# A change to a kernel

A Trainium2 kernel in Tile. Each change is traced through the code before it is run; then its result is given, and at the end why.

## The inputs

From the reference program:

~~~python
kernel_name = 'mk_gnn_ffn_d1_gnn_r8_b6500b'
def setup_inputs(seed: int=0):
    np.random.seed(seed)
    _w = jnp.asarray
    def _rec_inputs():
        import jax
        import jax.numpy as jnp
        _gk = jax.random.key(seed)
        x = -0.0002928 + 1 * jax.random.normal(jax.random.fold_in(_gk, 1), (2048, 256), jnp.float32)
        _s = jax.random.randint(jax.random.fold_in(_gk, 2), (32768,), 0, 2048, jnp.int32)
        _d = jax.random.randint(jax.random.fold_in(_gk, 3), (32768,), 0, 2048, jnp.int32)
        _loop = jnp.arange(2048, dtype=jnp.int32)
        src = jnp.concatenate([_s, _d, _loop])
        dst = jnp.concatenate([_d, _s, _loop])
        _o = jnp.argsort(dst, stable=True)
        src = src[_o]
        dst = dst[_o]
        edge_weight = 0.000469736 + 0.999927 * jax.random.normal(jax.random.fold_in(_gk, 12), (67584,), jnp.float32)
        node_vec1 = jax.random.uniform(jax.random.fold_in(_gk, 13), (2048, 1), jnp.float32, 0.0, 1)
        return (x, src, dst, edge_weight, node_vec1)
    x, src, dst, edge_weight, node_vec1 = _rec_inputs()
    def _L0_gnn_setup():
        import jax, jax.numpy as jnp
        import numpy as np
        IN_FEATURES = 2048
        OUT_FEATURES = 2048
        NNZ = 125000
        BATCH = 256
        key = jax.random.key(seed)
        k1, k2, k3 = jax.random.split(key, 3)
        x = jax.random.normal(k1, (IN_FEATURES, BATCH), dtype=jnp.float32)
        values = jax.random.normal(k2, (NNZ,), dtype=jnp.float32)
        indices = jax.random.randint(k3, (2, NNZ), 0, OUT_FEATURES, dtype=jnp.int64)
        bias = jnp.zeros((OUT_FEATURES, 1), dtype=jnp.float32)
        return {'x': x, 'values': values, 'indices': indices, 'bias': bias}
    _L0_gnn_all = _L0_gnn_setup()
    _L0_gnn_in = {k: v for k, v in _L0_gnn_all.items() if k in ()}
    del _L0_gnn_all
    def _L0_ffn_setup():
        import jax, jax.numpy as jnp
        import numpy as np
        TOP_K = 2
        LN_EPS = 1e-05
        key = jax.random.key(seed)
        ks = jax.random.split(key, 8)
        B, S, D, E, H = (16, 1024, 256, 8, 1024)
        x = jax.random.normal(ks[0], (B, S, D), dtype=jnp.float32)
        Wr = jax.random.normal(ks[1], (D, E), dtype=jnp.float32) * 0.1
        br = jnp.zeros((E,), dtype=jnp.float32)
        ln_g = jnp.ones((E, D), dtype=jnp.float32)
        ln_b = jnp.zeros((E, D), dtype=jnp.float32)
        W1 = jax.random.normal(ks[2], (E, D, H), dtype=jnp.float32) * (1.0 / np.sqrt(D))
        b1 = jnp.zeros((E, H), dtype=jnp.float32)
        W2 = jax.random.normal(ks[3], (E, H, D), dtype=jnp.float32) * (1.0 / np.sqrt(H))
        b2 = jnp.zeros((E, D), dtype=jnp.float32)
        return {'x': x, 'Wr': Wr, 'br': br, 'ln_g': ln_g, 'ln_b': ln_b, 'W1': W1, 'b1': b1, 'W2': W2, 'b2': b2}
    _L0_ffn_all = _L0_ffn_setup()
    _L0_ffn_in = {k: v for k, v in _L0_ffn_all.items() if k in ('Wr', 'br', 'ln_g', 'ln_b', 'W1', 'b1', 'W2', 'b2')}
    del _L0_ffn_all
    return {'x': x, 'src': src, 'dst': dst, 'edge_weight': edge_weight, 'node_vec1': node_vec1, 'L0_ffn_Wr': _L0_ffn_in['Wr'], 'L0_ffn_br': _L0_ffn_in['br'], 'L0_ffn_ln_g': _L0_ffn_in['ln_g'], 'L0_ffn_ln_b': _L0_ffn_in['ln_b'], 'L0_ffn_W1': _L0_ffn_in['W1'], 'L0_ffn_b1': _L0_ffn_in['b1'], 'L0_ffn_W2': _L0_ffn_in['W2'], 'L0_ffn_b2': _L0_ffn_in['b2']}
~~~

## The kernel

This version passes the check below. Parts that the changes do not touch are left out, as marked.

~~~python
from contextlib import ExitStack
import concourse.bass as bass
import concourse.tile as tile
from concourse import mybir
from concourse._compat import with_exitstack
from concourse.bass import ds
from concourse.masks import make_identity
F32 = mybir.dt.float32
BF16 = mybir.dt.bfloat16
F16 = mybir.dt.float16
I32 = mybir.dt.int32
AF = mybir.ActivationFunctionType
OP = mybir.AluOpType
# ... lines 14 to 19 stand in the diff
def kernel_body(
    ctx: ExitStack,
    tc: tile.TileContext,
    x: bass.AP,
    src: bass.AP,
    dst: bass.AP,
    edge_weight: bass.AP,
    node_vec1: bass.AP,
    Wr: bass.AP,
    br: bass.AP,
    ln_g: bass.AP,
    ln_b: bass.AP,
    W1: bass.AP,
    b1: bass.AP,
    W2: bass.AP,
    b2: bass.AP,
    out: bass.AP,
):
    nc = tc.nc
    N, D = x.shape
    NE, _, H = W1.shape
    E = src.shape[0]
    NB = N // P
    EJ = E // P
    KD = D // P
    KH = H // P
    GC = 2
    NG = N // GC
    GQ = NG // P
    RK = NB * GC
# ... lines 50 to 56 stand in the diff
    NF = (2 * N // P + NE - 1) // TT
    NU = NF + NE
    DX = D + NE
    RW = D + 4
    AHEAD = 2
    EARLY = 3
    consts = ctx.enter_context(tc.tile_pool(name="consts", bufs=1))
    small = ctx.enter_context(tc.tile_pool(name="small", bufs=2))
    dram = ctx.enter_context(tc.tile_pool(name="dram", bufs=1, space=DRAM))
    gnn = ctx.enter_context(ExitStack())
    xpool = gnn.enter_context(tc.tile_pool(name="xpool", bufs=1))
    first_i = xpool.tile([P, 1], I32, name="first_i")
    nc.sync.dma_start(first_i, dst.rearrange("(p j) -> p j", p=P)[:, 0:1])
    acc = consts.tile([P, NB, DX], F32, name="acc")
    xv = x.rearrange("(b p) d -> p b d", p=P)
    xn_sb = xpool.tile([P, NB, DX], F32, name="xn_sb")
    for q in range(4):
        s = slice(q * NB // 4, (q + 1) * NB // 4)
        (nc.sync, nc.scalar)[q % 2].dma_start(acc[:, s, :D], xv[:, s, :])
    nv_rows = small.tile([NB, P], F32, name="nv_rows", bufs=1)
    nc.sync.dma_start(nv_rows, node_vec1.rearrange("(b p) o -> b (p o)", p=P))
    b1_rows = small.tile([NE * KH, P], F32, name="b1_rows", bufs=1)
    nc.sync.dma_start(b1_rows, b1.rearrange("e (c p) -> (e c) p", p=P))
    g_rows = small.tile([NE * KD, P], F32, name="g_rows", bufs=1)
    nc.sync.dma_start(g_rows, ln_g.rearrange("e (k p) -> (e k) p", p=P))
    be_rows = small.tile([NE * KD, P], F32, name="be_rows", bufs=1)
    nc.sync.dma_start(be_rows, ln_b.rearrange("e (k p) -> (e k) p", p=P))
    wr_sb = consts.tile([P, KD, NE], F32, name="wr_sb")
    nc.scalar.dma_start(wr_sb, Wr.rearrange("(k p) e -> p k e", p=P))
    br_sb = consts.tile([P, NE], F32, name="br_sb")
    nc.scalar.dma_start(br_sb, bass.AP(tensor=br.tensor, offset=br.offset, ap=[[0, P], [1, NE]]))
    ident = consts.tile([P, P], F32, name="ident")
    make_identity(nc, ident)
    jp = consts.tile([P, P], I32, name="jp")
    nc.gpsimd.iota(jp, pattern=[[1, P]], base=0, channel_multiplier=-1)
    before = consts.tile([P, P], BF16, name="before")
    nc.vector.tensor_scalar(before, jp, 0.0, None, op0=OP.is_gt)
# ... lines 94 to 104 left out
    tok1 = consts.tile([P, NB, 4], F16, name="tok1")
    nc.gpsimd.iota(tok1, pattern=[[P, NB], [0, 4]], base=1, channel_multiplier=1,
                   allow_small_or_imprecise_dtypes=True)
    spare_r = consts.tile([P, TT], F32, name="spare_r")
    nc.gpsimd.iota(spare_r, pattern=[[P, TT]], base=N, channel_multiplier=1,
                   allow_small_or_imprecise_dtypes=True)
    seen = consts.tile([P, NE], F32, name="seen")
    nc.gpsimd.iota(seen, pattern=[[NB, NE]], base=0, channel_multiplier=0,
                   allow_small_or_imprecise_dtypes=True)
    lists = consts.tile([P, P], F32, name="lists")
    slot_e = consts.tile([P, NU], F32, name="slot_e")
    tile_0 = consts.tile([P, TT, NU], F32, name="tile_0")
    slot_i = consts.tile([1, NU + 2], I32, name="slot_i")
    xr_d = dram.tile([N + TS, RW], F32, name="xr_d")
    y_d = dram.tile([N + TS, D], F32, name="y_d")
    cols_d = dram.tile([NE, P, KH + 2 * KD], F32, name="cols_d")
    none = consts.tile([P, RW], F32, name="none")
    nc.vector.memset(none, 0.0)
    nc.vector.memset(none[:, D:D + 2], -1.0)
    iota_b = consts.tile([P, P], BF16, name="iota_b")
    nc.vector.tensor_copy(iota_b, iota_p)
    iota_h = consts.tile([P, P], F16, name="iota_h")
    nc.vector.tensor_copy(iota_h, iota_p)
    col0 = consts.tile([P, GQ], F32, name="col0")
    nc.gpsimd.iota(col0, pattern=[[GC * P, GQ]], base=0, channel_multiplier=GC,
                   allow_small_or_imprecise_dtypes=True)
    col16 = consts.tile([P, GQ], F32, name="col16")
    nc.vector.tensor_scalar(col16, col0, -float(NB), None, op0=OP.mult)
    colm = consts.tile([P, GQ], F32, name="colm")
    nc.vector.tensor_scalar(colm, col0, -1.0, -0.5, op0=OP.mult, op1=OP.add)
    colp = consts.tile([P, GQ], F32, name="colp")
# ... lines 136 to 147 stand in the diff
    used_q = find.tile([P, GQ], F32, name="used_q")
    blk = find.tile([P, GQ], F32, name="blk")
    blk_i = find.tile([P, GQ], I32, name="blk_i")
    mid = find.tile([P, GQ], F32, name="mid")
    at = find.tile([P, GQ], F32, name="at")
    at_i = find.tile([P, GQ], I32, name="at_i")
    def find_blocks(pf, q0, q1):
        less = find.tile([P, GQ, P], F32, name="less")
        l = less[:, q0:q1, :]
        nc.vector.tensor_tensor(l, pf[:, None, :].to_broadcast([P, q1 - q0, P]),
                                col0[:, q0:q1, None].to_broadcast([P, q1 - q0, P]), OP.is_lt)
        nc.vector.tensor_reduce(blk[:, q0:q1], l, AX.X, OP.add)
        nc.vector.tensor_scalar(blk[:, q0:q1], blk[:, q0:q1], -1.0, 0.0, op0=OP.add, op1=OP.max)
        nc.vector.tensor_copy(blk_i[:, q0:q1], blk[:, q0:q1])
        nc.vector.tensor_scalar(mid[:, q0:q1], blk[:, q0:q1], float(EJ), EJ / 2, op0=OP.mult,
                                op1=OP.add)
    def get_run(q):
        runs[q] = find.tile([P, EJ], I32, name="run", bufs=3)
        nc.gpsimd.indirect_dma_start(
            out=runs[q],
            out_offset=None,
            in_=dst.rearrange("(p j) -> p j", p=P),
            in_offset=bass.IndirectOffsetOnAxis(ap=blk_i[:, q:q + 1], axis=0),
        )
    nc.scalar.activation(find.tile([P, 1], F32, name="sign_0"), eps_sb, AF.Sign)
    def count_before(q):
# ... lines 174 to 207 stand in the diff
        cl = prep.tile([P, P], F32, name="cl")
        nc.scalar.activation(cl, d_i, AF.Identity, bias=col16[:, q:q + 1], scale=float(NB))
        b_i = prep.tile([P, P], I32, name="b_i")
        nc.vector.tensor_scalar(b_i, s_i, 7, None, op0=OP.arith_shift_right)
        f = prep.tile([P, 2, P], F32, name="f")
        nc.vector.scalar_tensor_tensor(f[:, 0, :], b_i, -float(P), s_i, op0=OP.mult, op1=OP.add)
# ... lines 214 to 228 stand in the diff
                             accum_out=used_q[:, q:q + 1])
# ... lines 230 to 262 stand in the diff
            pa = ps_a.tile([P, 4, P], F32, name="pa")
            for m in range(4):
# ... lines 265 to 284 stand in the diff
    ads, acs = {}, {}
    ET = mybir.EngineType
    ALL = {ET.DVE, ET.Pool, ET.PE, ET.Activation, ET.SP}
    with tc.manual_schedule(engines=ALL):
        first = find.tile([P, 1], F32, name="first")
        nc.vector.tensor_copy(first, first_i)
        diag = find.tile([P, P], F32, name="diag")
        nc.vector.tensor_scalar(diag, ident, first, None, op0=OP.mult)
        pf = ps_s.tile([P, 2, 512], F32, name="py1")[:, 0, :P]
        nc.tensor.matmul(pf, ones, diag, start=True, stop=True)
        find_blocks(pf, 0, 1)
        get_run(0)
        find_blocks(pf, 1, GQ)
        get_run(1)
        bn = small.tile([P, NB, 6], F32, name="bn", bufs=1)
# ... lines 300 to 351 stand in the diff
                rs = small.tile([P, NB], F32, name="rs", bufs=1)
                nc.vector.reciprocal(rs, sd)
                shift = small.tile([P, NB], F32, name="shift", bufs=1)
# ... lines 355 to 361 stand in the diff
                for rows in (b1_rows, g_rows, be_rows, nv_rows):
                    m = rows.shape[0]
                    nc.tensor.transpose(tr[:, o:o + m], rows, ident[:m, :m])
                    o += m
                for k in range(KD):
                    nc.tensor.matmul(tr[:, nt:nt + NE], ones, wr_sb[:, k, :], start=(k == 0),
                                     stop=(k == KD - 1))
                nc.scalar.copy(cols, tr[:, :nt])
                nv_c = cols[:, NE * (KH + 2 * KD):]
                by_e = consts.tile([P, NE, KH + 2 * KD], F32, name="by_e")
                o = 0
                for lo, m in ((0, KH), (KH, KD), (KH + KD, KD)):
                    nc.vector.tensor_copy(by_e[:, :, lo:lo + m],
                                          cols[:, o:o + NE * m].rearrange("p (e n) -> p e n", n=m))
                    o += NE * m
                nc.sync.dma_start(cols_d.rearrange("e p c -> p e c"), by_e)
                wc = consts.tile([P, KD, NE], F32, name="wc")
# ... lines 379 to 390 stand in the diff
                        nc.tensor.matmul(pl[:, 0, b * NE:(b + 1) * NE], xT[:, 2 * b + k, :],
# ... lines 392 to 399 stand in the diff
                    for k in range(KD):
                        nc.tensor.transpose(pt[:, 2 * b + k, :],
# ... lines 402 to 409 stand in the diff
                less_m = small.tile([P, NB], F32, name="less_m", bufs=1)
                nc.vector.scalar_tensor_tensor(less_m, mv[:, :, 0], -1.0, nv_c, op0=OP.mult,
                                               op1=OP.subtract)
                nc.vector.tensor_tensor(acc[:, :, D:], xn_sb[:, :, D:],
                                        sd[:, :, None].to_broadcast([P, NB, NE]), OP.mult)
                nc.sync.dma_start(xr_d[N:, :].rearrange("(t p) c -> p t c", p=P),
                                  none[:, None, :].to_broadcast([P, TT, RW]))
                nc.sync.dma_start(y_d[N:, :].rearrange("(t p) d -> p t d", p=P),
                                  none[:, None, :D].to_broadcast([P, TT, D]))
            if n == NH - 3:
# ... lines 420 to 426 stand in the diff
            add(*p)
        late = []
    edges.close()
    _, (n_used,) = nc.values_load_multi_w_load_instructions(
        used_i, min_val=0, max_val=E,
# ... lines 432 to 438 stand in the diff
        for b in range(NB):
            nc.vector.tensor_scalar(acc[:, b, :D], acc[:, b, :D], nv_c[:, b:b + 1], None,
# ... lines 441 to 448 stand in the diff
        ) as ps_any:
            off = anyp.tile([P, NB], F32, name="off", bufs=1)
            nc.gpsimd.iota(off, pattern=[[-P, NB]], base=0, channel_multiplier=0,
                           allow_small_or_imprecise_dtypes=True)
            with tc.For_i(0, E // P, 1) as t:
                cells = []
                for name, a, dt in (("s_t", src, I32), ("d_t", dst, I32),
                                    ("w_t", edge_weight, F32)):
                    cell = anyp.tile([P, 1], dt, name=name)
                    nc.sync.dma_start(cell, by_tile(a)[ds(t, 1)].rearrange("t p o -> (t p) o"))
                    cells.append(cell)
                s_t, d_t, w_t = cells
                g = anyp.tile([P, DX], F32, name="g")
                nc.gpsimd.indirect_dma_start(
                    out=g,
                    out_offset=None,
                    in_=xn_d[:, :],
                    in_offset=bass.IndirectOffsetOnAxis(ap=d_t, axis=0),
                )
                s_f = anyp.tile([P, 1], F32, name="s_f")
                nc.vector.tensor_copy(s_f, s_t)
                s_b = anyp.tile([P, NB], F32, name="s_b")
                nc.vector.tensor_scalar(s_b, off, s_f, None, op0=OP.add)
                for b in range(NB):
                    hot = anyp.tile([P, P], F32, name="hot")
                    nc.vector.tensor_scalar(hot, iota_p, s_b[:, b:b + 1], w_t, op0=OP.is_equal,
                                            op1=OP.mult)
                    ps = ps_any.tile([P, DX], F32, name="ps")
                    nc.tensor.matmul(ps, hot, g, start=True, stop=True)
                    nc.vector.tensor_add(acc[:, b, :], acc[:, b, :], ps)
    right = lambda name, bufs, **k: ctx.enter_context(
        tc.tile_pool(name=name, bufs=bufs, side="right", reuse_waits="tile", **k))
# ... lines 481 to 483 left out
    ps_x = ctx.enter_context(tc.tile_pool(name="ps_x", bufs=1, side="right", space=PSUM))
    ps_r = ctx.enter_context(tc.tile_pool(name="ps_r", bufs=1, side="right", space=PSUM))
    route_s = ctx.enter_context(ExitStack())
    route = route_s.enter_context(
        tc.tile_pool(name="route", bufs=2, side="right", reuse_waits="tile"))
# ... lines 489 to 503 left out
        def __init__(self, i, n, set_, to, head_, early=False):
            self.i, self.n, self.set, self.to, self.head, self.early = i, n, set_, to, head_, early
    sets = [new_set(wpool, i) for i in range(AHEAD + 1)]
    tos = [wpool.tile([P, TT], I32, name=f"to_i{i}") for i in range(AHEAD + 7)]
    heads = [new_head(wpool, i) for i in range(2)]
    LAST = 2
    FIRST = SURE - LAST
    numbers = list(range(FIRST - EARLY)) + list(range(SURE - EARLY, NF))
    numbers = list(range(EARLY)) + numbers
    whole = [Slot(k, TT, i % len(sets), i % (AHEAD + 2), i % 2, i < EARLY)
             for i, k in enumerate(numbers)]
# ... lines 515 to 517 left out
    with tc.manual_schedule(engines=ALL - {ET.Pool}):
# ... lines 519 to 521 left out
        squares = route.tile([P, NB], F32, name="squares", bufs=1)
# ... lines 523 to 528 left out
        def wide(s, t):
            return t[:, :, None].to_broadcast(s["full"])
# ... lines 531 to 535 left out
        def scales(s):
            b0 = s["b"]
# ... lines 538 to 540 left out
            nc.vector.tensor_mul(ms, less_m[:, b0:b0 + s["n"]], r[:, 1, :])
            s["rec"] = rec = route.tile([P, s["n"], RW], F32, name=f"rec{s['i']}", bufs=1)
            for j in range(s["n"]):
                nc.scalar.activation(rec[:, j, :D], acc[:, b0 + j, :D], AF.Identity,
                                     bias=ms[:, j:j + 1], scale=r[:, 1, j:j + 1])
            nc.sync.dma_start(y_d[:N, :].rearrange("(b p) d -> p b d", p=P)[:, b0:b0 + s["n"], :],
                              acc[:, b0:b0 + s["n"], :D])
        def logits(s):
            s["z"] = z = route.tile(s["full"], F32, name=f"z{s['i']}", bufs=1)
            nc.vector.tensor_mul(z, acc[:, s["b"]:s["b"] + s["n"], D:], wide(s, s["r"][:, 0, :]))
            nc.vector.tensor_add(z, z, br_sb[:, None, :].to_broadcast(s["full"]))
            s["top"] = route.tile([P, 2, s["n"]], F32, name=f"top{s['i']}", bufs=1)
            s["hit"] = route.tile([P, s["n"], 2, NE], F32, name=f"hit{s['i']}", bufs=1)
        def best(s, i):
            top, hit, rec, z = s["top"], s["hit"], s["rec"], s["z"]
            io = iota_p[:, None, :NE].to_broadcast(s["full"])
# ... lines 557 to 559 left out
            nc.vector.scalar_tensor_tensor(other, other, float(NE), io, op0=OP.mult, op1=OP.add)
            nc.vector.tensor_reduce(rec[:, :, D + i], other, AX.X, OP.min)
            nc.vector.tensor_tensor(hit[:, :, i, :], io,
                                    rec[:, :, D + i:D + i + 1].to_broadcast(s["full"]), OP.is_equal)
            if i == 0:
                nc.vector.scalar_tensor_tensor(z, hit[:, :, 0, :], -3.0e38, z, op0=OP.mult,
                                               op1=OP.add)
        def count(s):
# ... lines 568 to 574 left out
            nc.vector.tensor_reduce(more, sel.rearrange("p b e -> p e b"), AX.X, OP.add)
# ... lines 576 to 578 left out
        def sum_counts(s):
# ... lines 580 to 582 left out
            nc.tensor.matmul(pc, ones_b, seen_b[:, None, :].to_broadcast(s["full"]), start=False,
# ... lines 584 to 594 left out
        def set_shares(s):
            e, rec = s["odds"], s["rec"]
            both = route.tile([P, s["n"]], F32, name=f"both{s['i']}", bufs=1)
            nc.vector.tensor_scalar(both, e, 1.0, None, op0=OP.add)
# ... lines 599 to 602 left out
        def places(s):
            at_e = route.tile([P, s["n"], 2, NE], F32, name=f"at_e{s['i']}", bufs=1)
            nc.vector.tensor_tensor(at_e, s["hit"],
                                    s["pc"][:, :, None, :].to_broadcast([P, s["n"], 2, NE]), OP.mult)
            place = route.tile([P, s["n"] * 2], F32, name=f"place{s['i']}", bufs=1)
            nc.vector.tensor_reduce(place, at_e.rearrange("p b i e -> p (b i) e"), AX.X, OP.add)
            place_i = route.tile([P, s["n"] * 2], I32, name=f"place_i{s['i']}", bufs=1)
            nc.vector.tensor_copy(place_i, place)
            spots_i = route.tile([P, 2, s["n"] * 2], I32, name=f"spots_i{s['i']}", bufs=1)
# ... lines 612 to 614 left out
            nc.vector.tensor_copy(spots, spots_i[:, :, :, None].to_broadcast([P, 2, s["n"] * 2, 2]))
        def enlist(s):
# ... lines 617 to 619 left out
            each = iota_h[:, None, :].rearrange("p o (a t) -> p o a t", t=2).to_broadcast(hot)
            in_lo = route.tile([P, 2 * NA, P], F16, name="in_lo", bufs=1)[:, :n, :]
            nc.vector.tensor_tensor(split(in_lo), s["spots"][:, 0, :, None, :].to_broadcast(hot),
                                    each, OP.is_equal)
            in_hi = route.tile([P, 2 * NA, P], F16, name="in_hi", bufs=1)[:, :n, :]
            nc.vector.tensor_tensor(split(in_hi), s["spots"][:, 1, :, None, :].to_broadcast(hot),
                                    each, OP.is_equal)
            tk = tok1[:, s["b"]:s["b"] + s["n"], :].rearrange("p b (i t) -> p (b i) t", t=2)
            nc.vector.tensor_tensor(split(in_hi), split(in_hi), tk[:, :, None, :].to_broadcast(hot),
                                    OP.mult)
# ... lines 630 to 636 left out
        def choose(s):
            pos = route.tile([P, NA], F32, name="pos", bufs=1)
            nc.vector.scalar_tensor_tensor(pos, s["pc"][:, :, 0], 1.0, s["sel"][:, :, 0],
                                           op0=OP.add, op1=OP.mult)
            for h in range(2):
                j = slice(h * NA // 2, (h + 1) * NA // 2)
                n = [P, NA // 2, TS]
                nc.vector.tensor_tensor(chosen[:, j, :], pos[:, j, None].to_broadcast(n),
                                        place1[:, None, :].to_broadcast(n), OP.is_equal)
# ... lines 646 to 653 left out
        def early(ps):
# ... lines 655 to 657 left out
            nc.vector.tensor_tensor(
                tk, listed[:, 0, :].rearrange("p (e t) -> p e t", e=NE)[:, :EARLY, :TT],
                flags[:, 1:1 + EARLY, None].to_broadcast([P, EARLY, TT]), OP.mult)
            to = route.tile([P, EARLY, TT], F32, name="to_0", bufs=1)
            nc.vector.scalar_tensor_tensor(to, tk, 0.5,
                                           spare_r[:, None, :].to_broadcast([P, EARLY, TT]),
                                           op0=OP.is_lt, op1=OP.mult)
            for u in (1, 0, 2):
                nc.vector.scalar_tensor_tensor(tos[whole[u].to], tk[:, u, :], -1.0, to[:, u, :],
                                               op0=OP.add, op1=OP.max)
                get_rows(whole[u], n=NA * P)
            nc.scalar.copy(lists_0, listed[:, 0, :])
        def slots(ps):
            small_t = lambda name, dt=F32: route.tile([P, NE], dt, name=name, bufs=1)
            flag = flags[:, 1:1 + NE]
            tiles_i = small_t("tiles_i", I32)
            nc.vector.tensor_tensor(tiles_i, ps, over, OP.add)
            nc.vector.tensor_scalar(tiles_i, tiles_i, 7, None, op0=OP.arith_shift_right)
            odd_i = small_t("odd_i", I32)
# ... lines 677 to 683 left out
            nc.vector.scalar_tensor_tensor(n_of[:, 0, :], even, 0.5, flag, op0=OP.mult,
                                           op1=OP.subtract)
# ... lines 686 to 689 left out
            nc.vector.tensor_scalar(skip[:, 0, :], skip[:, 0, :], float(TT), float(NB),
                                    op0=OP.mult, op1=OP.add)
            nc.vector.tensor_sub(skip[:, 1, :NE - 1], tiles[:, 1:NE], tiles[:, :NE - 1])
            nc.vector.scalar_tensor_tensor(skip[:, 1, :NE - 1], skip[:, 1, :NE - 1], float(NB),
                                           n_of[:, 1, :NE - 1], op0=OP.add, op1=OP.subtract)
            past = route.tile([P, NU, NE - 1], F32, name="past", bufs=1)
            spans = ((0, slice(0, NF)), (1, slice(NF, NU)))
            for i, r in spans:
                n = [P, r.stop - r.start, NE - 1]
                nc.vector.tensor_tensor_scan(upto[:, i, :], ones[:, :NE], n_of[:, i, :], 0.0,
                                             op0=OP.mult, op1=OP.add)
                nc.vector.tensor_tensor(
                    past[:, r, :], iota_p[:, :n[1], None].to_broadcast(n),
                    upto[:, i, None, :NE - 1].to_broadcast(n), OP.is_ge)
            nc.vector.tensor_reduce(slot_e, past, AX.X, OP.add)
            nc.vector.tensor_copy(slot_i[:, :NU], slot_e[0:1, :])
            nc.vector.tensor_copy(slot_i[:, NU:], upto[0:1, :, NE - 1])
            for i, r in spans:
                n = [P, r.stop - r.start, NE - 1]
                nc.vector.tensor_tensor(past[:, r, :], past[:, r, :],
                                        skip[:, i, None, :NE - 1].to_broadcast(n), OP.mult)
            skipped = route.tile([P, NU], F32, name="skipped", bufs=1)
            nc.vector.tensor_reduce(skipped, past, AX.X, OP.add)
            nc.vector.scalar_tensor_tensor(skipped[:, :NF], flag[:, :1].to_broadcast([P, NF]),
                                           float(TT), skipped[:, :NF], op0=OP.mult, op1=OP.add)
            nc.vector.scalar_tensor_tensor(skipped[:, NF:], tiles[:, :1].to_broadcast([P, NE]),
                                           -1.0, skipped[:, NF:], op0=OP.add, op1=OP.add)
            nc.vector.tensor_tensor(tile_0, tile_0,
                                    skipped[:, None, :].to_broadcast([P, TT, NU]), OP.add)
# ... lines 719 to 734 left out
        def get_weights(s, e1, e2, e3, e4):
            xs, w1, w2, ec, b2r = sets[s.set]
            nc.sync.dma_start(ec, e2.rearrange("o p c -> p (o c)"))
            nc.sync.dma_start(w1, e1.rearrange("o (k p) h -> p (o k) h", p=P))
            nc.sync.dma_start(w2, e3.rearrange("o (c p) d -> p (o c) d", p=P))
            nc.sync.dma_start(b2r, e4.to_broadcast([P, D]))
        def get_rows(s, into=None, rows=None, n=N + TS):
            for t in range(s.n):
                nc.gpsimd.indirect_dma_start(
                    out=(sets[s.set][0] if into is None else into)[:, t, :],
                    out_offset=None,
                    in_=(xr_d if rows is None else rows)[:n, :],
                    in_offset=bass.IndirectOffsetOnAxis(ap=tos[s.to][:, t:t + 1], axis=0),
# ... lines 748 to 753 left out
        def load_rows(s):
            tk = slotp.tile([P, TT], F32, name="tk")
            for t in range(s.n):
                pick = slotp.tile([P, P], F32, name="pick", bufs=1)
                nc.vector.scalar_tensor_tensor(pick, iota_p, tile_0[:, t, s.i:s.i + 1], lists,
                                               op0=OP.is_equal, op1=OP.mult,
                                               accum_out=tk[:, t:t + 1])
            to = slotp.tile([P, TT], F32, name="to")
            nc.vector.scalar_tensor_tensor(to[:, :s.n], tk[:, :s.n], 0.5, spare_r[:, :s.n],
                                           op0=OP.is_lt, op1=OP.mult)
            nc.vector.scalar_tensor_tensor(tos[s.to][:, :s.n], tk[:, :s.n], -1.0, to[:, :s.n],
                                           op0=OP.add, op1=OP.max)
# ... lines 766 to 778 left out
        def scale_rows(s, pt):
            ec = sets[s.set][3]
            xeT = heads[s.head][0]
            for k in range(KD):
                nc.vector.tensor_scalar(xeT[:, k, :], pt[:, k, :s.n * P], ec[:, KH + k:KH + k + 1],
                                        ec[:, KH + KD + k:KH + KD + k + 1],
                                        op0=OP.mult, op1=OP.add)
        def set_weights(s):
            xs, w1, w2, ec, b2r = sets[s.set]
# ... lines 788 to 793 left out
            nc.vector.tensor_reduce(wt, wr, AX.X, OP.add)
            for t in range(s.n):
                nc.scalar.activation(b2w[:, t, :], b2r, AF.Copy, scale=wt[:, t:t + 1])
        def layer_1(s, between={}):
            xs, w1, w2, ec, b2r = sets[s.set]
            xeT = heads[s.head][0]
            hT = slotp.tile([P, KH, TS], F32, name="hT")
            for c in range(KH):
                if c in between:
                    between[c]()
# ... lines 804 to 810 left out
        def layer_2(s, hT, put, between={}):
            w2 = sets[s.set][2]
            xeT, wt, b2w = heads[s.head]
            for t in range(s.n):
                if t in between:
                    between[t]()
                py = ps_y.tile([P, D], F32, name="py")
                for c in range(KH):
                    nc.tensor.matmul(py, hT[:, c, t * P:(t + 1) * P], w2[:, c, :],
                                     start=(c == 0), stop=(c == KH - 1))
                ys = slotp.tile([P, D], F32, name="ys")
                nc.vector.scalar_tensor_tensor(ys, py, wt[:, t:t + 1], b2w[:, t, :], op0=OP.mult,
                                               op1=OP.add)
                put(s, t, ys)
        def put_y(s, t, ys):
            st = nc.gpsimd.indirect_dma_start(
                out=y_d[:, :],
                out_offset=bass.IndirectOffsetOnAxis(ap=tos[s.to][:, t:t + 1], axis=0),
                in_=ys,
                in_offset=None,
                compute_op=OP.add,
            )
            group = f"slot{s.early}{s.i}"
            tc.declare_no_dep(st.ins, group=group, reason="rows are unique in a slot")
            tc.add_to_no_dep_group(group, st.ins)
        def put_out(s, t, ys):
            st = nc.gpsimd.indirect_dma_start(
                out=out,
                out_offset=bass.IndirectOffsetOnAxis(ap=tos[s.to][:, t:t + 1], axis=0),
                in_=ys,
                in_offset=None,
                bounds_check=N - 1,
                oob_is_err=False,
            )
            tc.declare_no_dep(st.ins, group=f"last{s.i}", reason="rows are unique in a slot")
            tc.add_to_no_dep_group(f"last{s.i}", st.ins)
        def run_slot(s, nxt, more=(), between={}, put=put_y):
            for m in more:
                m()
            hT = layer_1(s)
            if nxt is not None:
                head(nxt)
            layer_2(s, hT, put, between)
        def later(load, *slots):
            return [lambda s=s: load(s) for s in slots]
        for u in range(EARLY):
            nc.vector.tensor_copy(sets[u][0], none[:, None, :].to_broadcast([P, TT, RW]))
            get_weights(whole[u], W1[u:u + 1], cols_d[u:u + 1], W2[u:u + 1], b2[u:u + 1])
# ... lines 859 to 868 stand in the diff
            if p == NA // 2 - 1:
                roots(first_b)
                scales(first_b)
                logits(first_b)
                best(first_b, 0)
            elif p == NA // 2:
                best(first_b, 1)
                count(first_b)
                sum_counts(first_b)
                shares(first_b)
                nc.scalar.activation(warm, eps_sb, AF.Sqrt)
            elif p == NA // 2 + 1:
                choose(first_b)
        gnn.close()
        ps_h = ctx.enter_context(tc.tile_pool(name="ps_h", bufs=3, space=PSUM))
        ps_y = ctx.enter_context(tc.tile_pool(name="ps_y", bufs=2, space=PSUM))
        set_shares(first_b)
        places(first_b)
        roots(last_b)
        enlist(first_b)
        pt = choose_rows(first_b)
        scale_rows(whole[0], pt)
        list_rows(first_b)
        hT = layer_1(whole[0])
        early(first_b["all"])
        scales(last_b)
        logits(last_b)
# ... lines 896 to 908 left out
        nc.vector.tensor_tensor(lists, listed[:, 1, :], lists_0, OP.add)
        _, offs = nc.values_load_multi_w_load_instructions(
            slot_i[0:1, :NU], engines=[mybir.EngineType.SP], min_val=0, max_val=NE - 1,
            skip_runtime_bounds_check_because="a count of at most NE - 1 ends",
# ... lines 913 to 918 left out
        more_w = ctx.enter_context(tc.tile_pool(name="more_w", bufs=1, reuse_waits="tile"))
# ... lines 920 to 925 left out
        for u in range(3, FIRST):
            more = later(load_slot if u + 2 <= FIRST else load_rows, whole[u + 2])
            more += later(load_slot, *{4: halves[:1], 5: halves[1:2], 7: final[:1], 8: final[1:]}.get(u, []))
            also = {FIRST - 2: halves[0], FIRST - 1: final[0]}.get(u)
            run_slot(whole[u], whole[u + 1], more, {1: lambda: head(also)} if also else {})
    _, (n_whole, n_half) = nc.values_load_multi_w_load_instructions(
        slot_i[0:1, NU:NU + 2], min_val=0, max_val=NF,
        skip_runtime_bounds_check_because="the sums of the experts' slots",
    )
    with ExitStack() as nest:
        for u in range(FIRST, len(whole)):
            nest.enter_context(tc.If(n_whole > whole[u].i))
# ... lines 938 to 941 left out
    with ExitStack() as nest:
        for u, s in enumerate(halves):
            nest.enter_context(tc.If(n_half > s.i - NF))
# ... lines 945 to 949 left out
    with tc.manual_schedule(engines=ALL - {ET.Pool}):
# ... lines 951 to 953 left out
        for i, s in enumerate(final):
# ... lines 955 to 961 left out
_INS = ["x", "src", "dst", "edge_weight", "node_vec1", "L0_ffn_Wr", "L0_ffn_br", "L0_ffn_ln_g",
        "L0_ffn_ln_b", "L0_ffn_W1", "L0_ffn_b1", "L0_ffn_W2", "L0_ffn_b2"]
def kernel(**inputs):
# ... lines 965 to 969 left out
    for name in _INS:
        a = np.ascontiguousarray(inputs[name])
        arrays[f"in_{name}"] = a
        args.append(nc.dram_tensor(f"in_{name}", a.shape, mybir.dt.from_np(a.dtype),
                                   kind="ExternalInput").ap())
    args.append(nc.dram_tensor("out_0", (2048, 256), F32, kind="ExternalOutput").ap())
# ... lines 976 to 979 left out
~~~

## The check

Each version is built for the chip and then run in the instruction-level simulator with its race detector on. The run must end, and the outputs must be finite and agree with the reference within bounds. A version can fail by a data race, a semaphore race, a deadlock, NaN or inf, wrong values, a read of memory that it has not written, or a refusal by the build. The simulator fills memory that was never written with NaN and refuses most reads of bytes that still belong to an earlier tile. Tile gives a tile its slot at its first write; tiles of one tag take their slots in the order in which the code first writes them, while other ready work may be reordered; a deadlock over slots is found when the kernel is built. The race detector takes semaphore waits and drains, with what follows from them, as order. Queue order serves between TensorE's matmuls and transposes, except in the row-tile case below; on another engine it does not order a compute instruction's write after an earlier compute instruction's read, whatever the distance. It also counts as data races, when nothing orders them, two engines on one PSUM bank and 32-partition quadrant, reads included; two matmuls from different row tiles of one tiling mode into one bank and quadrant; and two Pool instructions in which different Q7 cores both read or both write the same 16 partitions, the cores being counted from each operand's start partition. A wait on an engine's compute instruction covers its earlier compute instructions. Most reads of SBUF or PSUM bytes last written under another tensor's name are refused, padding included.

## Change 1, to the kernel above

~~~diff
--- before.py
+++ after.py
@@ -14,6 +14,7 @@
 AX = mybir.AxisListType
 PSUM = bass.MemoryType.PSUM
 DRAM = bass.MemoryType.DRAM
+WAITS = mybir.DependencyInfo(mybir.DependencyClass.Sync, mybir.DependencyReason.DATA)
 P = 128
 EPS = 1e-5
 @with_exitstack
@@ -50,7 +51,7 @@
     GB = P // GC
     GH = GB // 2
     QP = P // RK
-    CB = 4
+    CS = (2, 3, 4, 4, 3)
     TS = 256
     TT = TS // P
     SURE = (2 * N // P - NE) // TT
@@ -136,12 +137,17 @@
     nc.vector.tensor_scalar(colp, col0, 1.0, -0.5, op0=OP.mult, op1=OP.add)
     c15 = consts.tile([P, 1], F32, name="c15")
     nc.vector.memset(c15, 1.5)
-    cols_1 = gnn.enter_context(tc.tile_pool(name="cols_1", bufs=CB))
+    cols_1 = gnn.enter_context(tc.tile_pool(name="cols_1", bufs=max(CS)))
     ps_s = gnn.enter_context(tc.tile_pool(name="ps_s", bufs=2, space=PSUM))
     edges = gnn.enter_context(ExitStack())
-    cols_0 = edges.enter_context(tc.tile_pool(name="cols_0", bufs=CB))
+    cols_0 = edges.enter_context(tc.tile_pool(name="cols_0", bufs=max(CS)))
+    groups = [range(sum(CS[:g]), sum(CS[:g + 1])) for g in range(len(CS))]
+    pool_of = {cb: (cols_1, cols_0)[g % 2] for g, cbs in enumerate(groups) for cb in cbs}
     pool = lambda name, bufs, **k: edges.enter_context(tc.tile_pool(name=name, bufs=bufs, **k))
     find = pool("find", 1)
+    iota_w = pool("ps_i", 1, space=PSUM).tile([P, 512], F32, name="iota_t")[:, :P // 2]
+    nc.vector.tensor_copy(iota_w, iota_b.bitcast(F32))
+    iota_t = iota_w.bitcast(BF16)
     one_d = lambda t: t.rearrange("(e o) -> e o", o=1)
     wins = [None] * GQ
     runs = [None] * GQ
@@ -174,34 +180,35 @@
         sign = find.tile([P, EJ], BF16, name="sign")
         nc.scalar.activation(sign, runs[q], AF.Sign, bias=colp[:, q:q + 1], scale=-1.0,
                              accum_out=at[:, q:q + 1])
-    def get_win(q):
+    def get_at(q):
         a = at[:, q:q + 1]
         nc.vector.scalar_tensor_tensor(a, a, 0.5, mid[:, q:q + 1], op0=OP.mult, op1=OP.add)
         nc.vector.tensor_scalar(at_i[:, q:q + 1], a, float(E - P), None, op0=OP.min)
         wins[q] = []
-        for name, t, dt in (("s", src, I32), ("d", dst, I32), ("w", edge_weight, F32)):
-            w = find.tile([P, P], dt, name=f"win_{name}", bufs=3)
-            nc.gpsimd.indirect_dma_start(
-                out=w,
-                out_offset=None,
-                in_=one_d(t),
-                in_offset=bass.IndirectOffsetOnAxis(ap=at_i[:, q:q + 1], axis=0),
-            )
-            wins[q].append(w)
+    def get_win(q):
+        name, t, dt = (("s", src, I32), ("d", dst, I32), ("w", edge_weight, F32))[len(wins[q])]
+        w = find.tile([P, P], dt, name=f"win_{name}", bufs=3)
+        nc.gpsimd.indirect_dma_start(
+            out=w,
+            out_offset=None,
+            in_=one_d(t),
+            in_offset=bass.IndirectOffsetOnAxis(ap=at_i[:, q:q + 1], axis=0),
+        )
+        wins[q].append(w)
     def block_stats(bn, mv, t, blocks):
         for b in blocks:
             nc.vector.bn_stats(bn[:, b, :], t[:, b, :D])
             nc.vector.bn_aggr(mv[:, b, :], bn[:, b, :])
     prep = pool("prep", 2)
     keys = pool("keys", 3)
-    hotl = pool("hotl", 2)
-    hotr = pool("hotr", 2)
+    hotl = pool("hotl", 3)
+    hotr = pool("hotr", 3)
     rowsp = pool("rowsp", 3)
-    ps_k = pool("ps_k", 1, space=PSUM)
     ps_a = pool("ps_a", 3, space=PSUM)
     two = lambda t, g, n: t[:, g * GH:(g + 1) * GH, None, :].to_broadcast([P, GH, n // 2, 2])
-    pair = lambda n: iota_b[:, None, :n].rearrange("p o (n t) -> p o n t", t=2) \
+    pair = lambda n: iota_t[:, None, :n].rearrange("p o (n t) -> p o n t", t=2) \
                                         .to_broadcast([P, GH, n // 2, 2])
+    by_half = lambda t: t.rearrange("p (h g) -> p h g", g=GH)
     parts = {}
     def keys_of(q):
         s_i, d_i, _ = wins[q]
@@ -214,15 +221,18 @@
         nc.vector.tensor_tensor(f[:, 1, :], cl, b_i, OP.add)
         return f
     def turn_keys(q, f):
-        pk = ps_k.tile([P, 3, P], F32, name="pk")
+        pk = ps_a.tile([P, 4, P], F32, name="pa")
         for i in range(2):
             nc.tensor.transpose(pk[:, i, :], f[:, i, :], ident)
         nc.tensor.transpose(pk[:, 2, :], wins[q][2], ident)
-        w2 = keys.tile([P, P, 3, 2], BF16, name="w2")
+        w2 = keys.tile([P, P // GH, 3, GH, 2], BF16, name="w2")
         k2 = keys.tile([P, 2, P, 2], BF16, name="k2")
-        for i, t in ((0, k2[:, 0]), (2, w2[:, :, 0, :]), (1, k2[:, 1])):
-            nc.scalar.copy(t, pk[:, i, :, None].to_broadcast([P, P, 2]))
-        parts[q] = (k2, w2, pk[:, 2, :])
+        for i, t in ((0, k2[:, 0]), (2, w2[:, :, 0]), (1, k2[:, 1])):
+            nc.scalar.copy(t, (by_half(pk[:, i]) if i == 2 else pk[:, i])[..., None]
+                           .to_broadcast(t.shape))
+        rest = prep.tile([P, P], F32, name="r0")
+        nc.scalar.copy(rest, pk[:, 2, :])
+        parts[q] = (k2, w2, rest)
         own = prep.tile([P, P], F32, name="own")
         nc.scalar.activation(own, wins[q][1], AF.Abs, bias=colm[:, q:q + 1], scale=1.0)
         nc.scalar.activation(own, own, AF.Relu, bias=c15, scale=-1.0,
@@ -230,33 +240,37 @@
     def next_part(q, i):
         k2, w2, rest = parts[q]
         r = prep.tile([P, P], F32, name=f"r{i}")
-        nc.vector.tensor_tensor(r, rest, w2[:, :, i - 1, 0], OP.subtract)
-        nc.scalar.copy(w2[:, :, i, :], r[:, :, None].to_broadcast([P, P, 2]))
+        nc.vector.tensor_tensor(by_half(r), by_half(rest), w2[:, :, i - 1, :, 0], OP.subtract)
+        nc.scalar.copy(w2[:, :, i], by_half(r)[..., None].to_broadcast([P, P // GH, GH, 2]))
         parts[q] = (k2, w2, r)
-    def make_hots(n, between=None):
+    def make_hots(n, *between, ahead=None):
         k2, w2, _ = parts[n // 4]
         g = n % 4
         hl = hotl.tile([P, GH, P], BF16, name="hl")
         nc.vector.tensor_tensor(hl.rearrange("p g (n t) -> p g n t", t=2),
                                 two(k2[:, 0], g, P), pair(P), OP.is_equal)
-        if between:
-            between[0]()
+        if ahead:
+            ahead()
         eq = hotr.tile([P, GH, RK], BF16, name="eq")
         nc.vector.tensor_tensor(eq.rearrange("p g (n t) -> p g n t", t=2),
                                 two(k2[:, 1], g, RK), pair(RK), OP.is_equal)
-        if between:
-            between[1]()
-        hr = hotr.tile([P, GH, 3, RK], BF16, name="hr")
-        w = w2[:, g * GH:(g + 1) * GH].rearrange("p g i t -> p (g i) t")
-        nc.vector.tensor_tensor(
-            hr.rearrange("p g i (n t) -> p (g i) n t", t=2),
-            eq[:, :, None, :].to_broadcast([P, GH, 3, RK]),
-            w[:, :, None, :].to_broadcast([P, GH * 3, RK // 2, 2]), OP.mult)
+        for b in between:
+            b()
+        hr = hotr.tile([P, 3, GH, RK], BF16, name="hr")
+        def times(engine, i0, i1):
+            return engine.tensor_tensor(
+                hr[:, i0:i1].rearrange("p i g (n t) -> p (i g) n t", t=2),
+                eq[:, None, :, :].to_broadcast([P, i1 - i0, GH, RK]),
+                w2[:, g, i0:i1].rearrange("p i g t -> p (i g) t")[:, :, None, :]
+                .to_broadcast([P, (i1 - i0) * GH, RK // 2, 2]), OP.mult)
+        v = times(nc.vector, 0, 2)
+        third = times(nc.gpsimd, 2, 3)
+        tc.add_manual_dep(third.ins, v.ins.name, WAITS, reason="beside one-hots of rows")
         return hl, hr
     def make_cols(n, hl, hr):
         cb, h = n // 2, n % 2
         if h == 0:
-            ads[cb] = dram.tile([P, NB, P], F32, name="ad", bufs=CB)
+            ads[cb] = dram.tile([P, NB, P], F32, name="ad", bufs=4)
         ad_v = ads[cb].rearrange("(m j) b r -> (j b) m r", m=GB // QP)
         ar = rowsp.tile([P, GH // QP, P], F32, name="ar")
         for m0 in range(0, GH // QP, 4):
@@ -265,20 +279,20 @@
                 for i in range(3):
                     for j in range(QP):
                         g = (m0 + m) * QP + j
-                        nc.tensor.matmul(pa[j * RK:(j + 1) * RK, m, :], hr[:, g, i, :],
+                        nc.tensor.matmul(pa[j * RK:(j + 1) * RK, m, :], hr[:, i, g, :],
                                          hl[:, g, :], start=(i == 0), stop=(i == 2),
                                          tile_position=(0, j * RK))
             nc.scalar.copy(ar[:, m0:m0 + 4, :], pa)
         nc.sync.dma_start(ad_v[:, h * GH // QP:(h + 1) * GH // QP, :], ar)
         if h == 1:
-            acs[cb] = (cols_0, cols_1)[cb // CB % 2].tile([P, NB, P], F32, name="ac")
+            acs[cb] = pool_of[cb].tile([P, NB, P], F32, name="ac")
             nc.sync.dma_start(acs[cb], ads[cb])
-    def dense(g, b):
+    def dense(cbs, b):
         pa = ps_s.tile([P, 2, 512], F32, name="py1")
         for i in range(2):
-            for c in range(CB):
-                nc.tensor.matmul(pa[:, i, :DX], acs[g * CB + c][:, b + i, :],
-                                 xn_sb[:, g * CB + c, :], start=(c == 0), stop=(c == CB - 1))
+            for c in cbs:
+                nc.tensor.matmul(pa[:, i, :DX], acs[c][:, b + i, :], xn_sb[:, c, :],
+                                 start=(c == cbs[0]), stop=(c == cbs[-1]))
         return b, pa
     def add(b, pa):
         nc.vector.tensor_add(acc[:, b:b + 2, :], acc[:, b:b + 2, :], pa[:, :, :DX])
@@ -300,52 +314,62 @@
         mv = small.tile([P, NB, 2], F32, name="mv", bufs=1)
         block_stats(bn, mv, acc, range(0, 6))
         count_before(0)
-        get_win(0)
+        get_at(0)
+        for _ in range(3):
+            get_win(0)
         block_stats(bn, mv, acc, range(6, 9))
         count_before(1)
-        get_win(1)
+        get_at(1)
+        for _ in range(3):
+            get_win(1)
         get_run(2)
         get_run(3)
         block_stats(bn, mv, acc, range(9, 12))
         turn_keys(0, keys_of(0))
         block_stats(bn, mv, acc, range(12, 15))
-        f1 = []
-        def rest():
-            next_part(0, 2)
-            f1.append(keys_of(1))
-        hots = {0: make_hots(0, (lambda: next_part(0, 1), rest))}
+        count_before(2)
+        hots = {0: make_hots(0, lambda: next_part(0, 2), ahead=lambda: next_part(0, 1))}
+        todo = [(cbs, b) for cbs in groups for b in range(0, NB, 2)]
+        budget = 0
         late = []
         NH = 2 * NB
         for n in range(NH):
             q = n // 4
+            f = []
+            also = []
+            if n == 0:
+                also.append(lambda: f.append((1, keys_of(1))))
+            if n % 4 == 0 and q + 2 < GQ:
+                also.append(lambda: get_at(q + 2))
+            elif n % 4 == 1 and q + 1 < GQ:
+                also.append(lambda: next_part(q + 1, 1))
+            elif n % 4 == 2 and q + 1 < GQ:
+                also.append(lambda: next_part(q + 1, 2))
+            elif n % 4 == 3 and q + 2 < GQ:
+                also.append(lambda: f.append((q + 2, keys_of(q + 2))))
             if n + 1 < NH:
-                hots[n + 1] = make_hots(n + 1)
-            f = None
-            if n % 4 == 0 and q + 1 < GQ:
-                if q + 2 < GQ:
-                    count_before(q + 2)
-            elif n % 4 == 1 and q + 1 < GQ:
-                if q + 2 < GQ:
-                    get_win(q + 2)
-                    if q + 4 < GQ:
-                        get_run(q + 4)
-                next_part(q + 1, 1)
-            elif n % 4 == 2 and q + 1 < GQ:
-                next_part(q + 1, 2)
-            elif n % 4 == 3 and q + 2 < GQ:
-                f = keys_of(q + 2)
+                hots[n + 1] = make_hots(n + 1, *also)
+            if n % 4 < 3 and q + 2 < GQ:
+                get_win(q + 2)
+            elif n % 4 == 3 and q + 3 < GQ:
+                count_before(q + 3)
+                if q + 4 < GQ:
+                    get_run(q + 4)
             for p in late:
                 add(*p)
             late = []
             make_cols(n, *hots.pop(n))
-            g, k = divmod(n - 2 * CB - 1, 2 * CB)
-            if g >= 0 and k < 2 * CB - 1:
-                for b in range(2 * k, 2 * k + (4 if k == 2 * CB - 2 else 2), 2):
-                    late.append(dense(g, b))
-            if f is not None:
-                turn_keys(q + 2, f)
+            if n >= 9:
+                budget += 4
+            while len(todo) > NB // 2 and (budget >= len(todo[0][0]) or n == NH - 1):
+                cbs, b = todo.pop(0)
+                budget -= len(cbs)
+                if len(late) == 2:
+                    add(*late.pop(0))
+                late.append(dense(cbs, b))
+            for p in f:
+                turn_keys(*p)
             if n == 0:
-                turn_keys(1, f1.pop())
                 block_stats(bn, mv, acc, range(15, NB))
                 sd = small.tile([P, NB], F32, name="sd", bufs=1)
                 nc.scalar.activation(sd, mv[:, :, 1], AF.Sqrt, bias=eps_sb, scale=1.0)
@@ -355,7 +379,7 @@
                 nc.vector.scalar_tensor_tensor(shift, mv[:, :, 0], -1.0, rs, op0=OP.mult,
                                                op1=OP.mult)
             if n == 1:
-                tr = ps_k.tile([P, 3, P], F32, name="pk").rearrange("p a b -> p (a b)")
+                tr = ps_a.tile([P, 4, P], F32, name="pa").rearrange("p a b -> p (a b)")
                 nt = NE * KH + 2 * NE * KD + NB
                 cols = consts.tile([P, nt], F32, name="cols")
                 o = 0
@@ -379,12 +403,12 @@
                 nc.vector.scalar_tensor_tensor(
                     wc, tr[:, None, nt:nt + NE].to_broadcast([P, KD, NE]), -1.0 / D, wr_sb,
                     op0=OP.mult, op1=OP.add)
-            if 2 <= n < 6:
-                for b in range(4 * (n - 2), 4 * (n - 1)):
+            if 1 <= n < 5:
+                for b in range(4 * (n - 1), 4 * n):
                     nc.scalar.activation(xn_sb[:, b, :D], acc[:, b, :D], AF.Identity,
                                          bias=shift[:, b:b + 1], scale=rs[:, b:b + 1])
-            if 4 <= n < 8:
-                b0 = 4 * (n - 4)
+            if 3 <= n < 7:
+                b0 = 4 * (n - 3)
                 pl = ps_s.tile([P, 2, 512], F32, name="py1")
                 for b in range(4):
                     for k in range(KD):
@@ -392,8 +416,8 @@
                                          wc[:, k, :], start=(k == 0), stop=(k == KD - 1))
                 nc.scalar.copy(xn_sb[:, b0:b0 + 4, D:],
                                pl[:, 0, :4 * NE].rearrange("p (b e) -> p b e", e=NE))
-            if 3 <= n < 7:
-                b0 = 4 * (n - 3)
+            if 2 <= n < 6:
+                b0 = 4 * (n - 2)
                 pt = ps_s.tile([P, 2, 512], F32, name="py1").rearrange("p a (b r) -> p (a b) r",
                                                                        r=P)
                 for b in range(4):
@@ -402,8 +426,8 @@
                                             xn_sb[:, b0 + b, k * P:(k + 1) * P], ident)
                 xT = rowsp.tile([P, GH // QP, P], F32, name="ar")
                 nc.scalar.copy(xT, pt)
-            if 6 <= n < 10:
-                for b in range(4 * (n - 6), 4 * (n - 5)):
+            if 5 <= n < 9:
+                for b in range(4 * (n - 5), 4 * (n - 4)):
                     nc.scalar.activation(acc[:, b, :D], acc[:, b, :D], AF.Identity,
                                          bias=nv_c[:, b:b + 1], scale=1.0)
             if n == 8:
@@ -420,7 +444,7 @@
                 used = small.tile([P, 1], F32, name="used", bufs=1)
                 nc.vector.tensor_reduce(used, used_q, AX.X, OP.add)
                 used_i = small.tile([1, 1], I32, name="used_i", bufs=1)
-                pu = ps_k.tile([P, 3, P], F32, name="pk")[:, 0, :1]
+                pu = ps_a.tile([P, 4, P], F32, name="pa")[:, 0, :1]
                 nc.tensor.matmul(pu, ones, used, start=True, stop=True)
                 nc.vector.tensor_copy(used_i, pu[0:1, :])
         for p in late:
@@ -432,7 +456,6 @@
         skip_runtime_bounds_check_because="a count of edges",
     )
     xn_d = dram.tile([N, DX], F32, name="xn_d")
-    last_g = NB // CB - 1
     with tc.If(n_used < E):
         nc.sync.dma_start(xn_d.rearrange("(b p) d -> p b d", p=P), xn_sb)
         nc.sync.dma_start(acc[:, :, :D], xv)
@@ -441,8 +464,8 @@
                                     op0=OP.add)
         nc.vector.tensor_tensor(acc[:, :, D:], xn_sb[:, :, D:],
                                 sd[:, :, None].to_broadcast([P, NB, NE]), OP.mult)
-        for c in range(CB):
-            nc.vector.memset(acs[last_g * CB + c], 0.0)
+        for c in groups[-1]:
+            nc.vector.memset(acs[c], 0.0)
         by_tile = lambda t: t.rearrange("(t p o) -> t p o", p=P, o=1)
         with tc.tile_pool(name="any", bufs=2) as anyp, tc.tile_pool(
             name="ps_any", bufs=2, space=PSUM
@@ -859,10 +882,10 @@
         NP = NB // 2
         first_b, last_b = batch(0, 0, NA), batch(1, NA, NB - NA)
         warm = route.tile([P, 1], F32, name="warm", bufs=1)
-        late.append(dense(last_g, 0))
+        late.append(dense(groups[-1], 0))
         for p in range(NP):
             if p + 1 < NP:
-                late.append(dense(last_g, 2 * p + 2))
+                late.append(dense(groups[-1], 2 * p + 2))
             add(*late.pop(0))
             square(2 * p)
             square(2 * p + 1)
~~~

### Trace

1. The diff, hunk by hunk.
 - New constant `WAITS`.
 - `CB = 4` becomes `CS = (2, 3, 4, 4, 3)`.
 - `cols_1`/`cols_0` take `bufs=max(CS)`. `groups` and `pool_of` are new, and a PSUM pool `ps_i` holds a copy of `iota_b`.
 - `get_win` is split into `get_at` and one gather per call. `hotl`/`hotr` go from 2 to 3 buffers. `ps_k` goes.
 - `turn_keys` uses tag `pa`, lays `w2` out as `[P, P // GH, 3, GH, 2]` and copies the weights to `r0`.
 - `make_hots` lays `hr` out as `[P, 3, GH, RK]`; its third part is written by Pool under a manual dependency.
 - `make_cols` and `dense` index the new layouts and groups.
 - The loop is reordered, with a `budget` for `dense`.
 - `tr` and `pu` move to `pa`; the xn, logits and acc stages come one trip earlier.
 - The rare path and the final pass use `groups[-1]`.

2. Sizes: N=2048, NB=16, GC=2, NG=1024, GQ=8, RK=32, GB=64, GH=32, QP=4, NH=32. `P // GH` is 4, so `w2[:, g, ...]` with `g = n % 4` covers exactly 0..3. `sum(CS)` is 16 = NB.

3. PSUM banks. `ps_s` is 2 × `[P, 2, 512]` F32 = 4 banks, `ps_i` `[P, 512]` F32 = 1, and `ps_a` 3 × `[P, 4, P]` = 3. The total is 8, as before with `ps_k`. `tr` needs 64+32+16+8=120 columns of 512. The pools fit.

4. Is the iota copy legal and exact? `tensor_copy(iota_w, iota_b.bitcast(F32))` writes 64 fp32 words to PSUM, a 4-byte dtype as the Trainium skill's PSUM page requires of VectorE writes. Each word holds the bf16 pair (2k, 2k+1). The high half is an odd number of at least 1, so every word is a normal fp32 and survives an fp32 copy. Reads cover 128 bf16 values, all written. Each compare has one PSUM input (`pair`) and one SBUF input (`k2`), within that page's limit. Only VectorE touches this bank, and Pool's operands `eq`, `w2` and `hr` lie in SBUF.

5. SBUF growth. `hl` is 32·128·2 = 8 KiB, `eq` 2 KiB, `hr` 6 KiB: 16 KiB more, plus `r0` 1 KiB. Sum in KiB: acc 16.5, xn_sb 16.5, cols 64, runs 6.2, windows 4.5, less 4, sign 1, prep 8, keys 7.5, hots 48, rowsp 12, which makes 188.2. Printed constants and small tiles come to about 10. That gives about 199 of the roughly 208 usable, although some constants are left out. The right-side pools open after `edges.close()`. Nothing printed overflows.

6. Layout of `hr`. Output `p (i g) n t`, `eq[:, None, :, :]` broadcast over i, and `w2[:, g, i0:i1]` as `(i g) t` all run in i, g, column order. For slice 2:3 the counts are 32·32 on each side. `make_cols` reads `hr[:, i, g, :]`, which matches. `w2` is written at `w2[:, :, 0]` by `by_half(pk[:, i])`, shape `[P,4,32,2]`, and at `w2[:, :, i]` by `next_part`. Column 32h+g lands at [h, ., g], and `hl` takes the same columns through `g * GH`. Values agree.

7. Does Pool's part race? `third` reads `eq` (VectorE) and `w2` part 2 (ScalarE), and writes a part of `hr` disjoint from `v`; Tile draws those waits. The manual edge runs from `third.ins` to `v.ins.name`, later instruction first, as `issue_after` describes its edges. All Pool operands start at partition 0, so each core keeps its own 16 partitions. VectorE's later write to the `hr` slot follows the release by matmul. Closed.

8. Part order. Before the loop come `turn_keys(0)`, `next_part(0,1)` as `ahead`, and `next_part(0,2)` before `hr`. n=0: `keys_of(1)` and `get_at(2)` inside `make_hots(1)`, then `turn_keys(1)`. n=1 and 2: `next_part(1,1)` and `(1,2)`. n=3: `make_hots(4)` has all three parts of q=1. Middle trip n=13 (q=3): `next_part(4,1)`, with q=4 turned at n=11. Last: `turn_keys(7)` at n=23, its parts at n=25 and 26, first used at n=27.

9. Are the windows there before `keys_of`? `get_at(q+2)` empties the list at n%4==0, the three `get_win(q+2)` follow at n%4 = 0, 1, 2, and `keys_of(q+2)` unpacks at 3. `get_at(2)` needs `count_before(2)`, issued before the loop; `count_before(3)` is at n=3, and `count_before(7)` at n=19 after `get_run(7)` at n=15. Run 4 takes the slot of run 1, counted long before. A window of q+2 takes the slot of q−1, whose `turn_keys` ended earlier. No stale read.

10. Could the `ac` slots deadlock? Sets: g0 = 0,1 (cols_1), g1 = 2..4 (cols_0), g2 = 5..8 (cols_1), g3 = 9..12 (cols_0), g4 = 13..15 (cols_1). Tile `cb` is loaded at n=2cb+1. The budget gives 4 per trip from n=9: g0 costs 16 and ends at n=12, g1 costs 24 and ends at n=18, g2 costs 32 and ends at n=26. cb=7 is the fifth in cols_1, loaded at n=15 > 12. cb=10 is the fifth in cols_0, loaded at n=21 > 18. cb=13 needs a g2 slot at n=27 > 26. Inputs: g1 starts at n=13 with cb=4 loaded at n=9; g2 starts at n=19 with cb=8 at n=17; g3 starts at n=27 with cb=12 at n=25. Each wait points backward.

11. `ps_s` has two slots. At n=13 and 14 one `dense` runs, at n=15 two. At n=31 g3 still has 4 items; from the third on, `add(*late.pop(0))` comes before the next `dense`, so a slot is freed. The loop stops at `len(todo)` = 8, exactly g4, which the final pass runs as `dense(groups[-1], 2p)`, p=0..7. g4 lies in cols_1, alive past `edges.close()`, and the rare path zeroes 13..15.

12. Early stages. `shift` and `rs` come at n=0; xn blocks at n=1..4, `pt` at n=2..5 (blocks written at n−1), `pl` at n=3..6 with `xT` of n−1 and `wc` of n=1. `acc` gets `nv_c` added at n=5..8, after xn has read it; the first `add` comes at n=10. `pl` is written before `pt`, so `xT`'s slot is freed. Three `ar` slots hold `ar(n)`, `xT(n)` and one more without a cycle.

13. Tag `pa` shared by `pk`, `tr`, `pu` and the matmuls: TensorE writes in code order and each is read by an ACT or VectorE instruction later in the same trip, which depends on nothing further down. `pk` column 3 is never read. The transposes start at row 0 with full rows, as do the column-tiled matmuls, so no row tiles mix.

14. Weighing: nothing followed to a failure. The riskiest new access is Pool's write of `hr[:, 2:3]` beside VectorE's, closed by disjoint bytes, Tile's waits and the manual edge to `v`. Remaining doubt lies in the SBUF total with its left-out lines and the builder's handling of the manual edge. The forecast is a pass.

Verdict before the run: it passes the check (chance of passing: 80 in 100).

### Result

The version passed the check. It also gave the right result on a Trainium2 chip.

## Why change 1 passed

A near version read memory that it had not written, or went out of bounds:

~~~text
RuntimeError: Attempt to read data for sbuf tensor w2_283 (id: 66) accessed memory that's uninitialized
~~~

From that version to this one:

~~~diff
--- before.py
+++ after.py
@@ -250,4 +250,6 @@
         nc.vector.tensor_tensor(hl.rearrange("p g (n t) -> p g n t", t=2),
                                 two(k2[:, 0], g, P), pair(P), OP.is_equal)
+        if ahead:
+            ahead()
         eq = hotr.tile([P, GH, RK], BF16, name="eq")
         nc.vector.tensor_tensor(eq.rearrange("p g (n t) -> p g n t", t=2),
~~~

`next_part(q, i)` computes `r` from `rest` and `w2[:, :, i - 1, :, 0]`, then writes `w2[:, :, i]`. Part 1 must therefore exist before part 2 is taken, and both before `hr` multiplies `eq` by `w2`. `turn_keys` writes only part 0.

For q = 1 to 7 the loop supplies part 1 at n % 4 == 1 and part 2 at n % 4 == 2, through `*between`. For q = 0 the only part 1 call is the keyword argument in `make_hots(0, lambda: next_part(0, 2), ahead=lambda: next_part(0, 1))`. The new `make_hots` runs it solely through `if ahead:` / `ahead()`, placed before the `for b in between` loop.

The near version differs only by lacking those two lines. The argument is then accepted and dropped, so `next_part(0, 2)` subtracts a part 1 of `w2` that nothing wrote. The message, "sbuf tensor w2_283 ... uninitialized", names that tile; the exact reading instruction is not named, but the subtract is likely the first. Rule: every byte that a VectorE instruction reads must have been written first, which comes from the code's data flow and the message.

The kernel before the change had both calls, as `between[0]()` and `between[1]()`.

The trace in hindsight. Step 8 decided it: it lists `turn_keys(0)`, then "`next_part(0,1)` as `ahead`", then `next_part(0,2)` before `hr`. It does not quote the `if ahead:` lines that make the call.

Step 13 is false in "The transposes start at row 0 with full rows": those into `tr` take `m = rows.shape[0]`, which is 64, 16, 16 and 16 rows. They do start at row 0.

Recounted and correct: 8 banks, 188.2 KiB, dense groups ending at n = 12, 18 and 26, and 4 items left at n = 31.

Step 5 rested partly on left-out constants. The result settles that the build finds space and accepts the manual edge.

To carry over. When a helper's callbacks are split into positional and keyword arguments, check that the body calls each one, and that a tile built in parts gets every part written before the next part or the product reads it.
